# A change to a kernel

A Trainium2 kernel in raw Bass. Each change is traced through the code before it is run; then its result is given, and at the end why.

## The kernel

This version passes the check below. Parts that the changes do not touch are left out, as marked.

~~~python
from contextlib import ExitStack
import concourse.bass as bass
from concourse import mybir
ALU = mybir.AluOpType
ACT = mybir.ActivationFunctionType
X_AXIS = mybir.AxisListType.X
F32 = mybir.dt.float32
BF16 = mybir.dt.bfloat16
I32 = mybir.dt.int32
U32 = mybir.dt.uint32
U16 = mybir.dt.uint16
P = 128
HID = 64
EPS = 1e-5
GT = 8
REC = HID + 4
ROW0, ROW1, PLACE, TYPE = HID, HID + 1, HID + 2, HID + 3
PER_BANK = 512 // REC
def gnn_kernel(nc, x, src, dst, edge_attr, edge_type, W1e, b1e, W2e, b2e, W1n, b1n, W2n, b2n,
               rel_w, rel_root, rel_b, out):
    N = x.shape[0]
    E, ED = edge_attr.shape
    R = rel_w[0].shape[0]
    NB = -(-N // P)
    NP = NB * P
    LAST = N - (NB - 1) * P
    EP = 125
    EC = E // EP
# ... lines 29 to 44 stand in the diff
        def sb(name, shape, dt=F32):
            return ctx.enter_context(nc.sbuf_tensor(name, shape, dt))
        def ps(name, shape, dt=F32):
            return ctx.enter_context(nc.psum_tensor(name, shape, dt))
        def sem(name):
            return ctx.enter_context(nc.semaphore(name))
        ident = sb("ident", [P, P])
        ident_b = sb("ident_b", [P, P], BF16)
        ones = sb("ones", [P, P])
        before = sb("before", [P, P])
        iota_i = sb("iota_i", [P, P], I32)
# ... lines 56 to 66 stand in the diff
        b1e_all = sb("b1e_all", [P, HID])
        w2e = sb("w2e", [HID + 1, P])
        w1n = sb("w1n", [P, HID])
        w2n = sb("w2n", [HID, HID])
# ... lines 71 to 76 stand in the diff
        hn = sb("hn", [P, NB, HID])
        cat = sb("cat", [P, NP])
        dst_terms = sb("dst_terms", [P, BANKS, 512])
        terms_flat = dst_terms[:].rearrange("p a b -> p (a b)")
        deg = sb("deg", [P, 4, NB])
        stat = sb("stat", [P, 4, NB])
        arena1 = sb("arena1", [P, 10240])
        arena2 = sb("arena2", [P, 8 * EC + 1664])
        in_block = arena1[0:EP, 0:NB * EC // 2].bitcast(BF16).rearrange("p (k e) -> p k e", k=NB)
# ... lines 86 to 91 stand in the diff
        block_f, rank, slot_f = (edge_row(k) for k in range(4, 7))
        slot_i = edge_row(7, I32)
# ... lines 94 to 102 stand in the diff
        tiles_end = sb("tiles_end", [P, NB])
        first_slot = sb("first_slot", [P, NB])
        passed = sb("passed", [P, GT, NB - 1])
        off_f = sb("off_f", [P, GT])
        off_i = sb("off_i", [P, GT], I32)
# ... lines 108 to 128 stand in the diff
        def bank_view(t, c, a, b):
            n = len(bank_blocks(c))
            return t[:, c, 0:n * REC].rearrange("p (i w) -> p i w", w=REC)[:, :, a:b]
        pool_step = sem("pool_step")
        consts_made = sem("consts_made")
# ... lines 134 to 136 left out
        rel_in = sem("rel_in")
# ... lines 138 to 140 left out
        dve_step = sem("dve_step")
# ... lines 142 to 144 left out
        src_terms_out = sem("src_terms_out")
# ... lines 146 to 171 left out
        ea_turned = sem("ea_turned")
        ea_t_out = sem("ea_t_out")
        term_e_mm = sem("term_e_mm")
# ... lines 175 to 182 stand in the diff
        onehot_turned = sem("onehot_turned")
        onehot_out = sem("onehot_out")
        onehot_t_out = sem("onehot_t_out")
        terms_gathered = sem("terms_gathered")
        z_ready = sem("z_ready")
# ... lines 188 to 204 stand in the diff
            for t, a in ((dst_i, dst), (src_i, src), (type_i, edge_type)):
                sp.dma_start(t, a.rearrange("(p e) -> p e", p=EP)).then_inc(edges_in, 16)
            sp.wait_ge(zeroed, 1)
            sp.dma_start(xn[:, 0:NB - 1, :],
                         x[0:(NB - 1) * P, :].rearrange("(b p) f -> p b f", p=P)).then_inc(x_in, 16)
            sp.dma_start(xn[0:LAST, NB - 1, :], x[(NB - 1) * P:N, :]).then_inc(x_in, 16)
            attr = edge_attr.rearrange("(p e) f -> p (e f)", p=EP)
            def load_attr(g, s):
                sp.wait_ge(ea_turned, g + 1)
                sp.dma_start(ea[s][:], attr[:, bass.ds(g * P, P)]).then_inc(ea_in[s], 16)
            def store_table0(l):
                sp.wait_ge(src_terms_out, CH * (l + 1))
                sp.dma_start(table0.rearrange("(b p) f -> p b f", p=P), hn[:]).then_inc(table_stored, 16)
            store_table0(0)
            sp.wait_ge(off_ready, 1)
            sp.dma_start(offsets[0:1, :], off_i[0:NG, :]).then_inc(offsets_in, 16)
            with sp.Fori(0, EG // 2) as i:
                for s in range(2):
# ... lines 223 to 228 stand in the diff
                if l >= LAYERS:
                    k = l - LAYERS
# ... lines 231 to 242 stand in the diff
                         hn[:, 0:NB - 1, :]).then_inc(stored, 16)
            sp.dma_start(out[(NB - 1) * P:N, :], hn[0:LAST, NB - 1, :]).then_inc(stored, 16)
            sp.wait_ge(stored, 32)
        @block.gpsimd
        def _(pool):
            pool.memset(ident[:], 0.0).then_inc(pool_step, 1)
# ... lines 249 to 254 stand in the diff
            pool.affine_select(out=before[:], in_=ones[:], compare_op=ALU.is_gt, fill=0.0,
                               base=0, pattern=[[1, P]], channel_multiplier=-1).then_inc(consts_made, 1)
            pool.wait_ge(recs_blank, 16)
            with pool.Fori(0, EG // 2) as i:
                for s in range(2):
                    pool.wait_ge(rec_made, 3 * (2 * i + s) + 9)
                    pool.sem_inc(scatter_go, 1)
                    for j in range(GT):
                        pool.indirect_dma_start(
                            recs, bass.IndirectOffsetOnAxis(ap=addr_out[s][:, j:j + 1].bitcast(U32), axis=0),
                            rec_out[s][:, j, :], None).then_inc(rec_stored[s], 16)
            for l in range(2 * LAYERS):
# ... lines 267 to 281 stand in the diff
        def _(act):
            act.wait_ge(zeroed, 1)
            for i in range(GT):
                act.dma_start(we8[ED * i:ED * (i + 1), i, :], W1e[2 * HID:2 * HID + ED, :]).then_inc(weights_in, 16)
# ... lines 286 to 293 left out
            act.dma_start(b2n_c[:], b2n.rearrange("(f a) -> f a", a=1)).then_inc(weights_in, 16)
            act.dma_start(recs_by_group, no_edge[:].rearrange("p j w -> p (j w)").unsqueeze(1)
                          .to_broadcast([P, NG, GT * REC])).then_inc(recs_blank, 16)
# ... lines 297 to 302 stand in the diff
                    w = P * len(chunk(c))
                    act.wait_ge(turn_mm, CH * t + c + 1)
                    act.copy(cat[0:HID, 512 * c:512 * c + w], work[c % 2][0:HID, 0:w]).then_inc(turn_out, 1)
            def source_terms(l):
                for c in range(CH):
                    n = len(chunk(c))
                    act.wait_ge(term_mm, CH * l + c + 1)
                    act.copy(hn[:, 4 * c:4 * c + n, :],
                             work[c % 4][:, 0:P * n].rearrange("p (b w) -> p b w", b=n)[:, :, 0:HID]
                             ).then_inc(src_terms_out, 1)
            turn_state(0)
            source_terms(0)
            for q in (ea_t_out, onehot_out, onehot_t_out):
                act.sem_inc(q, 2)
            with act.Fori(0, EG // 2) as i:
                for s in range(2):
                    g = 2 * i + s
                    act.wait_ge(ea_turned, done(g))
                    act.wait_ge(term_e_mm, reusable(g))
                    act.copy(ea_t[s][:], work[s][:, 0:EP]).then_inc(ea_t_out, 1)
            for l in range(2 * LAYERS):
                if 0 < l < LAYERS:
                    source_terms(l)
                if l >= LAYERS:
                    k = l - LAYERS
# ... lines 328 to 330 left out
                                       scale=1.0 / HID).then_inc(sd_ready, 1)
                    turn_state(1 + k)
# ... lines 333 to 350 stand in the diff
                        act.wait_ge(mean_turned, CH * l + c + 1)
                        act.copy(mean_t[:, 512 * c:512 * c + w], work[c % 2][0:HID + 1, 0:w]).then_inc(mean_t_out, 1)
                    for c in range(CH):
                        w = P * len(chunk(c))
                        act.wait_ge(agg_mm, CH * l + c + 1)
                        act.copy(cat[HID:P, 512 * c:512 * c + w], work[2 + c % 2][HID:P, 0:w]).then_inc(agg_out, 1)
                    for c in range(CH):
                        w = P * len(chunk(c))
                        act.wait_ge(hidden_mm, CH * l + c + 1)
                        act.activation(hidden[:, 512 * c:512 * c + w], work[c % 2][0:HID, 0:w], ACT.Silu,
                                       bias=b1n_c[:, 0:1]).then_inc(hidden_out, 1)
            act.wait_ge(var_ready, 2)
            act.activation(stat[:, 2, :], stat[:, 1, :], ACT.Sqrt, bias=eps[:, 0:1],
# ... lines 364 to 370 stand in the diff
                    if c >= 2:
                        pe.wait_ge(turn_out, CH * t + c - 1)
                    for m, b in enumerate(chunk(c)):
                        ins = pe.transpose(work[c % 2][0:HID, m * P:(m + 1) * P], nodes[:, b, :], ident[:])
                    ins.then_inc(turn_mm, 1)
            def terms(l):
                for c in range(CH):
                    if c >= 4:
                        pe.wait_ge(src_terms_out, CH * l + c - 3)
                        pe.wait_ge(dst_terms_out, CH * l + c - 3)
                    for m, b in enumerate(chunk(c)):
                        ins = pe.matmul(work[c % 4][:, m * P:(m + 1) * P], cat[0:HID, b * P:(b + 1) * P],
                                        w_ab[:], start=True, stop=True)
                    ins.then_inc(term_mm, 1)
            turn_state(0, xn)
            pe.wait_ge(turn_out, CH)
# ... lines 387 to 389 left out
            pe.wait_ge(src_terms_out, CH)
            pe.wait_ge(dst_terms_out, CH)
# ... lines 392 to 398 stand in the diff
                    g = 2 * i + s
                    pe.wait_ge(ea_in[s], 16 * (i + 1))
                    pe.wait_ge(ea_t_out, reusable(g))
                    pe.transpose(work[s][:, 0:EP], ea[s][:], ident[0:EP, 0:EP]).then_inc(ea_turned, 1)
                    pe.wait_ge(ea_t_out, done(g))
                    pe.wait_ge(rec_made, 3 * g + 1)
                    pe.matmul(work[2 + s][0:EP, :], ea_t[s][:], we8[:].rearrange("p i f -> p (i f)"),
                              start=True, stop=True).then_inc(term_e_mm, 1)
            pe.wait_ge(offsets_in, 16)
            pe.wait_ge(consts_cast, 1)
            pe.wait_ge(rec_made, 3 * EG + 6)
            for l in range(2 * LAYERS):
                if 0 < l < LAYERS:
                    pe.wait_ge(state_ready, CH * l)
                    terms(l)
                if l < LAYERS:
                    pe.wait_ge(src_terms_out, CH * (l + 1))
                    pe.wait_ge(dst_terms_out, CH * (l + 1))
# ... lines 417 to 423 stand in the diff
                                pe.wait_ge(back_out, c - 1)
                            for m, b in enumerate(range(8 * c, min(8 * c + 8, NB))):
                                ins = pe.transpose(work[c % 2][:, m * HID:(m + 1) * HID],
                                                   cat[0:HID, b * P:(b + 1) * P], ident[0:HID, 0:HID])
                            ins.then_inc(back_mm, 1)
# ... lines 429 to 431 left out
                    turn_state(1 + k, x1 if k == 0 else hn)
                    pe.wait_ge(turn_out, CH * (2 + k))
                    for b in range(NB):
                        if b >= 4:
                            pe.wait_ge(y_out, NB * k + b - 3)
                            pe.wait_ge(root_out, NB * k + b - 3)
                        pe.matmul(work[b % 4][:, 0:(R + 1) * HID], cat[0:HID, b * P:(b + 1) * P],
# ... lines 439 to 463 stand in the diff
                    w = REC if l < LAYERS else HID
                    for j in range(GT):
                        ins = pe.matmul(sums[:, bass.ds(off[j], w)], onehot[s][:, j, :], msg[s][:, j, 0:w],
                                        start=False, stop=True, skip_group_check=True)
# ... lines 468 to 474 stand in the diff
                        if c >= 2:
                            pe.wait_ge(mean_t_out, CH * l + c - 1)
                        for m, b in enumerate(chunk(c)):
                            ins = pe.transpose(work[c % 2][0:HID + 1, m * P:(m + 1) * P], mean_n[:, b, :], ident[:])
                        ins.then_inc(mean_turned, 1)
                    for c in range(CH):
                        w = P * len(chunk(c))
                        pe.wait_ge(mean_t_out, CH * l + c + 1)
                        if c >= 2:
                            pe.wait_ge(agg_out, CH * l + c - 1)
                        pe.matmul(work[2 + c % 2][:, 0:w], w2e[:], mean_t[:, 512 * c:512 * c + w],
                                  start=True, stop=True).then_inc(agg_mm, 1)
                    for c in range(CH):
                        w = P * len(chunk(c))
                        pe.wait_ge(agg_out, CH * l + c + 1)
                        if c >= 2:
                            pe.wait_ge(hidden_out, CH * l + c - 1)
                        pe.matmul(work[c % 2][0:HID, 0:w], w1n[:], cat[:, 512 * c:512 * c + w],
                                  start=True, stop=True).then_inc(hidden_mm, 1)
                    for c in range(CH):
                        w = P * len(chunk(c))
                        pe.wait_ge(hidden_out, CH * l + c + 1)
                        if c >= 2:
                            pe.wait_ge(state_ready, CH * l + c - 1)
# ... lines 499 to 501 left out
        def _(dve):
            steps = [0]
            def step(ins):
                steps[0] += 1
                ins.then_inc(dve_step, 1)
                dve.wait_ge(dve_step, steps[0])
            for t in (xn[:, NB - 1, :], we8[:], w2e[:], no_edge[:]):
# ... lines 509 to 511 left out
            dve.memset(ones_e[:], 1.0)
            step(dve.memset(block_step[:], float(REC)))
# ... lines 514 to 523 stand in the diff
                for c in range(CH):
                    dve.wait_ge(src_terms_out, CH * l + c + 1)
                    for m, b in enumerate(chunk(c)):
                        at = REC * (b % PER_BANK)
                        ins = dve.tensor_copy(dst_terms[:, b // PER_BANK, at:at + HID],
                                              work[c % 4][:, m * P + HID:(m + 1) * P])
                    ins.then_inc(dst_terms_out, 1)
            destination_terms(0)
            dve.wait_ge(edges_in, 48)
            step(dve.tensor_scalar(part_i, dst_i, 7, None, ALU.logical_shift_right))
            step(dve.tensor_copy(block_f, part_i))
# ... lines 535 to 540 left out
            for k in range(NB):
                ins = dve.tensor_scalar(in_block[:, k, :], block_f, float(k), None, ALU.is_equal, ALU.add,
                                        accum_out=count[:, k:k + 1])
            ins.then_inc(counted, 1)
# ... lines 545 to 550 left out
            step(dve.tensor_scalar(first_slot[:], first_slot[:], float(P), -1.0, ALU.mult, ALU.add))
            step(dve.tensor_tensor(first_slot[0:EP, :], first_slot[0:EP, :], work[0][0:EP, 0:NB], ALU.add))
            assert steps[0] == RANKED
            step(dve.tensor_tensor(passed[:], tile_f[:].unsqueeze(2).to_broadcast([P, GT, NB - 1]),
                                   tiles_end[:, 0:NB - 1].unsqueeze(1).to_broadcast([P, GT, NB - 1]), ALU.is_ge))
            step(dve.tensor_tensor(passed[:], passed[:],
                                   block_step[:].unsqueeze(1).to_broadcast([P, GT, NB - 1]), ALU.mult))
            step(dve.tensor_reduce(off_f[:], passed[:], X_AXIS, ALU.add))
            dve.tensor_copy(off_i[:], off_f[:]).then_inc(off_ready, 1)
            for k in range(NB):
                step(dve.tensor_tensor_scan(rank, ones_e[0:EP, :], in_block[:, k, :], first_slot[0:EP, k:k + 1],
# ... lines 562 to 572 stand in the diff
                    dve.wait_ge(rec_stored[s], 16 * GT * i)
                dve.tensor_tensor(rec_out[s][:, :, 0:HID],
                                  work[2 + s][0:EP, :].rearrange("p (j f) -> p j f", j=GT),
                                  b1e_all[0:EP, :].unsqueeze(1).to_broadcast([EP, GT, HID]),
                                  ALU.add).then_inc(rec_made, 1)
                dve.tensor_copy(rec_out[s][:, :, HID:REC].bitcast(I32),
                                meta_i[:, bass.ds(GT * g, GT), :]).then_inc(rec_made, 1)
                dve.tensor_copy(addr_out[s][:], addr[:, bass.ds(GT * g, GT)]).then_inc(rec_made, 1)
            dve.sem_inc(rec_made, 6)
            for s in range(2):
                make_records(s, 0, s, True)
# ... lines 584 to 591 stand in the diff
                step(dve.tensor_tensor(v, v, stat[:, 0, :].unsqueeze(2).to_broadcast([P, NB, HID]), ALU.subtract))
                step(dve.tensor_tensor(res[:], v, v, ALU.mult))
                dve.tensor_reduce(stat[:, 1, :], res[:], X_AXIS, ALU.add).then_inc(var_ready, 1)
                dve.wait_ge(sd_ready, t)
                step(dve.reciprocal(stat[:, 3, :], stat[:, 2, :]))
                dve.tensor_tensor(res[:], v, stat[:, 3, :].unsqueeze(2).to_broadcast([P, NB, HID]),
                                  ALU.mult).then_inc(normed, 1)
            for l in range(2 * LAYERS):
                if 0 < l < LAYERS:
                    destination_terms(l)
                if l >= LAYERS:
                    k = l - LAYERS
                    if k == 0:
                        for c in range(-(-NB // 8)):
                            n = min(8, NB - 8 * c)
                            dve.wait_ge(back_mm, c + 1)
                            dve.tensor_tensor(v[:, 8 * c:8 * c + n, :],
                                              work[c % 2][:, 0:n * HID].rearrange("p (b f) -> p b f", b=n),
# ... lines 610 to 661 stand in the diff
                        bs = bank_blocks(c)
                        ins = dve.tensor_reduce(deg[:, 0, bs[0]:bs[-1] + 1], bank_view(sums_v, c, HID, REC),
                                                X_AXIS, ALU.add)
                    step(ins)
                    dve.tensor_scalar(mean_n[:, :, HID], deg[:, 0, :], 1.0, None, ALU.min)
                    step(dve.tensor_scalar(deg[:, 1, :], deg[:, 0, :], 1.0, None, ALU.max))
                    step(dve.reciprocal(deg[:, 2, :], deg[:, 1, :]))
                    for c in range(BANKS):
                        bs = bank_blocks(c)
                        ins = dve.tensor_tensor(mean_n[:, bs[0]:bs[-1] + 1, 0:HID], bank_view(sums_v, c, 0, HID),
                                                deg[:, 2, bs[0]:bs[-1] + 1].unsqueeze(2)
                                                .to_broadcast([P, len(bs), HID]), ALU.mult)
                        if l == LAYERS - 1:
                            ins = dve.tensor_scalar(bank_view(dst_terms, c, HID, REC), bank_view(sums_v, c, HID, REC),
                                                    1.0, None, ALU.max)
                    if l == LAYERS - 1:
                        step(ins)
                        for c in range(BANKS):
                            ins = dve.reciprocal(bank_view(dst_terms, c, HID, REC), bank_view(dst_terms, c, HID, REC))
                    ins.then_inc(mean_ready, 1)
                    for c in range(CH):
                        w = P * len(chunk(c))
                        dve.wait_ge(delta_mm, CH * l + c + 1)
                        at = cat[0:HID, 512 * c:512 * c + w]
                        dve.scalar_tensor_tensor(out=at, in0=work[2 + c % 2][0:HID, 0:w], scalar=b2n_c[:, 0:1],
                                                 in1=at, op0=ALU.add, op1=ALU.add).then_inc(state_ready, 1)
                else:
                    to = v if k == LAYERS - 1 else hn[:]
                    for c in range(BANKS):
                        bs = bank_blocks(c)
                        ins = dve.tensor_tensor(to[:, bs[0]:bs[-1] + 1, :], bank_view(sums_v, c, 0, HID),
                                                root[:, bs[0]:bs[-1] + 1, :], ALU.add)
                    step(ins)
                    if k < LAYERS - 1:
                        dve.tensor_scalar(hn[:], hn[:], 0.0, None, ALU.max).then_inc(layer_out, 1)
# ... lines 697 to 718 left out
~~~

## The check

Each version is built for the chip and then run in the instruction-level simulator with its race detector on. The run must end, and the outputs must be finite and agree with the reference within bounds. A version can fail by a data race, a semaphore race, a deadlock, NaN or inf, wrong values, a read of memory that it has not written, or a refusal by the build. The simulator fills memory that was never written with NaN and refuses most reads of bytes that still belong to an earlier tile.

## Change 1, to the kernel above

~~~diff
--- before.py
+++ after.py
@@ -29,16 +29,19 @@
     EG = EC // GT
     TILES = (E + NB * (P - 1)) // P
     NG = -(-TILES // GT)
-    PAIRS = NG // 2
+    QUADS = NG // 4
+    GP = GT - 1
     LAST_TILES = TILES - (NG - 1) * GT
     BANKS = -(-NB // PER_BANK)
     CH = -(-NB // 4)
     LAYERS = 3
-    assert EP * EC == E and EG % 2 == 0 and NG % 2 == 1 and GT * ED == P and R == 4
+    assert EP * EC == E and EG % 2 == 0 and NG % 4 == 1 and GT * ED == P and R == 4
     recs = nc.dram_tensor("recs", [NG * GT * P, REC], F32, kind="Internal").ap()
     table0 = nc.dram_tensor("table0", [NP, HID], F32, kind="Internal").ap()
     table1 = nc.dram_tensor("table1", [NP * R, HID], F32, kind="Internal").ap()
+    src_rows = nc.dram_tensor("src_rows", [NG, P], F32, kind="Internal").ap()
     recs_by_group = recs.rearrange("(g p j) w -> p g (j w)", p=P, j=GT)
+    last_tile_src = recs.rearrange("(g p j) w -> g p j w", p=P, j=GT)[:, :, GT - 1, ROW0:ROW0 + 1]
     def chunk(c):
         return range(4 * c, min(4 * c + 4, NB))
     with ExitStack() as ctx:
@@ -56,11 +59,12 @@
         iota_b = sb("iota_b", [P, P], BF16)
         iota_r = sb("iota_r", [P, R])
         tile_i = sb("tile_i", [P, GT], I32)
+        node_i = sb("node_i", [P, NB], I32)
+        node_f = sb("node_f", [P, NB])
         tile_f = sb("tile_f", [P, GT])
         block_step = sb("block_step", [P, NB - 1])
         zeros_b = sb("zeros_b", [P, 512], BF16)
         ones_e = sb("ones_e", [P, EC], BF16)
-        no_edge = sb("no_edge", [P, GT, REC])
         eps = sb("eps", [P, 1])
         we8 = sb("we8", [P, GT, HID])
         w_ab = sb("w_ab", [HID, 2 * HID])
@@ -71,6 +75,7 @@
         b1n_c = sb("b1n_c", [HID, 1])
         b2n_c = sb("b2n_c", [HID, 1])
         w_rel = [sb(f"w_rel{l}", [HID, R + 1, HID]) for l in range(LAYERS)]
+        w_twice = [sb(f"w_twice{l}", [P, R, HID]) for l in range(LAYERS)]
         b_rel = [sb(f"b_rel{l}", [P, HID]) for l in range(LAYERS)]
         xn = sb("xn", [P, NB, HID])
         x1 = sb("x1", [P, NB, HID])
@@ -86,6 +91,7 @@
         y_rows = arena1[:, 0:NB * R * HID].rearrange("p (b w) -> p b w", b=NB)
         root = arena1[:, NB * R * HID:NB * (R + 1) * HID].rearrange("p (b w) -> p b w", b=NB)
         v = arena1[:, NB * (R + 1) * HID:NB * (R + 2) * HID].rearrange("p (b w) -> p b w", b=NB)
+        weight = arena2[:, 0:NG * GT * R].rearrange("p (t r) -> p t r", r=R)
         def edge_row(k, dt=F32):
             return arena2[0:EP, k * EC:(k + 1) * EC].bitcast(dt)
         src_i, dst_i, type_i, part_i = (edge_row(k, I32) for k in range(4))
@@ -94,9 +100,14 @@
         mean_t = arena2[0:HID + 1, 0:NP]
         hidden = arena2[0:HID, NP:2 * NP]
         mean_n = arena2[:, 2 * NP:2 * NP + NB * (HID + 1)].rearrange("p (b w) -> p b w", b=NB)
-        meta = sb("meta", [EP, EC, 4])
-        meta_i = meta[:].bitcast(I32)
-        addr = sb("addr", [EP, EC], I32)
+        arena3 = sb("arena3", [P, 4 * EC])
+        meta = arena3[0:EP, :].rearrange("p (e w) -> p e w", w=4)
+        meta_i = meta.bitcast(I32)
+        src_onehot = [arena3[:, s * NB * P // 2:(s + 1) * NB * P // 2].bitcast(BF16)
+                      .rearrange("p (b e) -> p b e", b=NB) for s in range(2)]
+        arena4 = sb("arena4", [P, NB * 3 * HID // 2])
+        addr = arena4[0:EP, 0:EC].bitcast(I32)
+        src_split = arena4[:].bitcast(BF16).rearrange("p (b k f) -> p b k f", b=NB, k=3)
         count = sb("count", [EP, NB])
         tiles_i = sb("tiles_i", [P, NB], I32)
         tiles_f = sb("tiles_f", [P, NB])
@@ -108,21 +119,28 @@
         offsets = sb("offsets", [1, NG * GT], I32)
         ea = [sb(f"ea{s}", [EP, P]) for s in range(2)]
         ea_t = [sb(f"ea_t{s}", [P, EP]) for s in range(2)]
-        rec_out = [sb(f"rec_out{s}", [EP, GT, REC]) for s in range(2)]
         addr_out = [sb(f"addr_out{s}", [EP, GT], I32) for s in range(2)]
-        rec_in = [sb(f"rec_in{s}", [P, GT, REC]) for s in range(2)]
-        rows = [sb(f"rows{s}", [P, GT, HID]) for s in range(2)]
+        rec_in = [sb(f"rec_in{s}", [P, GT, REC]) for s in range(4)]
+        src_in = [sb(f"src_in{s}", [P, P], I32) for s in range(4)]
+        src_cols = sb("src_cols", [NG, P])
+        rows = [sb(f"rows{s}", [P, GP, HID]) for s in range(2)]
+        src_row = [sb(f"src_row{s}", [P, HID]) for s in range(2)]
+        src_t = [sb(f"src_t{s}", [P, 2, P]) for s in range(2)]
+        by_type = [sb(f"by_type{s}", [P, R, HID]) for s in range(2)]
         onehot_b = [sb(f"onehot_b{s}", [P, GT, P], BF16) for s in range(2)]
         onehot = [sb(f"onehot{s}", [P, GT, P]) for s in range(2)]
         onehot_t = [sb(f"onehot_t{s}", [P, GT, P]) for s in range(2)]
         z = [sb(f"z{s}", [P, GT, HID]) for s in range(2)]
         msg = [sb(f"msg{s}", [P, GT, REC]) for s in range(2)]
+        rec_out = [msg[s][0:EP, :, :] for s in range(2)]
+        no_edge = rec_in[3]
         is_type = [sb(f"is_type{s}", [P, GT, R]) for s in range(2)]
         share = [sb(f"share{s}", [P, GT]) for s in range(2)]
         sums = ps("sums", [P, BANKS * 512])
         sums_v = sums[:].rearrange("p (a b) -> p a b", a=BANKS)
         work = [ps(f"work{k}", [P, 512]) for k in range(4)]
-        turned = [work[s][:].bitcast(BF16) for s in range(2)]
+        turned = work[0][:].bitcast(BF16)
+        src_ps = work[1]
         gathered_ps = [work[2 + s] for s in range(2)]
         def bank_blocks(c):
             return range(PER_BANK * c, min(PER_BANK * c + PER_BANK, NB))
@@ -175,8 +193,15 @@
         rec_made = sem("rec_made")
         scatter_go = sem("scatter_go")
         rec_stored = [sem(f"rec_stored{s}") for s in range(2)]
-        rec_loaded = [sem(f"rec_loaded{s}") for s in range(2)]
+        rec_loaded = [sem(f"rec_loaded{s}") for s in range(4)]
         rec_used = sem("rec_used")
+        split_step = sem("split_step")
+        split_ready = sem("split_ready")
+        src_cols_in = sem("src_cols_in")
+        src_rows_stored = sem("src_rows_stored")
+        src_onehot_made = sem("src_onehot_made")
+        src_gathered = sem("src_gathered")
+        src_out = sem("src_out")
         gather_go = sem("gather_go")
         rows_in = [sem(f"rows_in{s}") for s in range(2)]
         onehot_made = sem("onehot_made")
@@ -188,17 +213,27 @@
         msg_ready = sem("msg_ready")
         summed = sem("summed")
         share_step = sem("share_step")
-        def done(n):
-            return n + 3
+        def done(n, start=2):
+            return n + 1 + start
         def reusable(n):
             return n + 1
-        USES = [PAIRS + 1, PAIRS]
-        ROWS_LAYER = [16 * (GT * PAIRS + LAST_TILES), 16 * GT * PAIRS]
+        RECS = 4
+        USES = [QUADS + 1, QUADS, QUADS, QUADS]
+        ROWS_LAYER = [16 * (GP * 2 * QUADS + LAST_TILES), 16 * GP * 2 * QUADS]
+        def rows_landed(l, i, u, nt):
+            return ROWS_LAYER[u % 2] * l + 16 * GP * (2 * i + u // 2) + 16 * nt
         def groups(eng, body):
-            with eng.Fori(0, PAIRS) as i:
-                body(i, 0, GT)
-                body(i, 1, GT)
-            body(PAIRS, 0, LAST_TILES)
+            with eng.Fori(0, QUADS) as i:
+                for u in range(4):
+                    body(i, u, GP)
+            body(QUADS, 0, LAST_TILES)
+        def staged_groups(eng, ahead, body):
+            ahead(0, 0)
+            with eng.Fori(0, QUADS) as i:
+                for u in range(4):
+                    ahead(i + (u + 1) // 4, (u + 1) % 4)
+                    body(i, u, GP)
+            body(QUADS, 0, LAST_TILES)
         block = ctx.enter_context(nc.Block())
         @block.sync
         def _(sp):
@@ -223,6 +258,10 @@
                     load_attr(2 * i + s, s)
             for s in range(2):
                 sp.wait_ge(rec_stored[s], 16 * GT * (EG // 2))
+            sp.dma_start(src_cols[:].unsqueeze(2), last_tile_src, allow_slow_non_contiguous=True).then_inc(src_cols_in, 16)
+            sp.wait_ge(src_cols_in, 16)
+            sp.dma_start(src_rows, src_cols[:]).then_inc(src_rows_stored, 16)
+            sp.wait_ge(src_rows_stored, 16)
             for l in range(2 * LAYERS):
                 if 0 < l < LAYERS:
                     store_table0(l)
@@ -231,12 +270,14 @@
                     sp.wait_ge(y_out, NB * (k + 1))
                     sp.dma_start(table1.rearrange("(b p r) f -> p b (r f)", p=P, r=R),
                                  y_rows).then_inc(table_stored, 16)
-                def load_group(i, s, nt, l=l):
-                    n = l * NG + 2 * i + s
-                    sp.wait_ge(rec_used, reusable(n))
-                    sp.dma_start(rec_in[s][:].rearrange("p j w -> p (j w)"),
-                                 recs_by_group[:, bass.ds(2 * i + s, 1), :].rearrange("p a w -> p (a w)")
-                                 ).then_inc(rec_loaded[s], 16)
+                def load_group(i, u, nt, l=l):
+                    g = 4 * i + u
+                    sp.wait_ge(rec_used, done(l * NG + g - 4, RECS))
+                    sp.dma_start(rec_in[u][:].rearrange("p j w -> p (j w)"),
+                                 recs_by_group[:, bass.ds(g, 1), :].rearrange("p a w -> p (a w)")
+                                 ).then_inc(rec_loaded[u], 16)
+                    sp.dma_start(src_in[u][:].bitcast(F32), src_rows[bass.ds(g, 1), :].to_broadcast([P, P])
+                                 ).then_inc(rec_loaded[u], 16)
                 groups(sp, load_group)
             sp.wait_ge(normed, 2)
             sp.dma_start(out[0:(NB - 1) * P, :].rearrange("(b p) f -> p b f", p=P),
@@ -249,6 +290,7 @@
             pool.memset(ones[:], 1.0).then_inc(pool_step, 1)
             pool.iota(iota_i[:], [[1, P]], base=0, channel_multiplier=0).then_inc(consts_made, 1)
             pool.iota(tile_i[:], [[1, GT]], base=0, channel_multiplier=GT).then_inc(consts_made, 1)
+            pool.iota(node_i[:], [[P, NB]], base=0, channel_multiplier=1).then_inc(consts_made, 1)
             pool.wait_ge(pool_step, 2)
             pool.affine_select(out=ident[:], in_=ident[:], compare_op=ALU.not_equal, fill=1.0,
                                base=0, pattern=[[-1, P]], channel_multiplier=1).then_inc(consts_made, 1)
@@ -267,15 +309,16 @@
                 pool.wait_ge(table_stored, 16 * (l + 1))
                 table = table0 if l < LAYERS else table1
                 field = ROW0 if l < LAYERS else ROW1
-                def gather(i, s, nt, l=l):
-                    n = l * NG + 2 * i + s
-                    pool.wait_ge(rec_used, reusable(n))
-                    pool.wait_ge(rec_loaded[s], 16 * (l * USES[s] + i + 1))
+                def gather(i, u, nt, l=l):
+                    n = l * NG + 4 * i + u
+                    s = u % 2
+                    pool.wait_ge(rec_used, done(n - 2, RECS))
+                    pool.wait_ge(rec_loaded[u], 32 * (l * USES[u] + i + 1))
                     pool.sem_inc(gather_go, 1)
                     for j in range(nt):
                         pool.indirect_dma_start(
                             rows[s][:, j, :], None, table,
-                            bass.IndirectOffsetOnAxis(ap=rec_in[s][:, j, field:field + 1].bitcast(U32), axis=0)
+                            bass.IndirectOffsetOnAxis(ap=rec_in[u][:, j, field:field + 1].bitcast(U32), axis=0)
                         ).then_inc(rows_in[s], 16)
                 groups(pool, gather)
         @block.scalar
@@ -297,6 +340,9 @@
             for l in range(LAYERS):
                 act.dma_start(w_rel[l][:, 0:R, :], rel_w[l].rearrange("r i o -> i r o")).then_inc(rel_in, 16)
                 act.dma_start(w_rel[l][:, R, :], rel_root[l]).then_inc(rel_in, 16)
+                for h in range(2):
+                    act.dma_start(w_twice[l][HID * h:HID * (h + 1), :, :],
+                                  rel_w[l].rearrange("r i o -> i r o")).then_inc(rel_in, 16)
                 act.dma_start(b_rel[l][:], rel_b[l].partition_broadcast(P)).then_inc(rel_in, 16)
             def turn_state(t):
                 for c in range(CH):
@@ -333,18 +379,28 @@
                     for b in range(NB):
                         act.wait_ge(rel_mm, NB * k + b + 1)
                         act.copy(y_rows[:, b, :], work[b % 4][:, 0:R * HID]).then_inc(y_out, 1)
-                def edge_group(i, s, nt, l=l):
-                    n = l * NG + 2 * i + s
+                def one_hots(i, u, l=l):
+                    n = l * NG + 4 * i + u
+                    s = u % 2
                     act.wait_ge(onehot_made, done(n))
                     act.wait_ge(summed, reusable(n))
                     act.copy(onehot[s][:], onehot_b[s][:]).then_inc(onehot_out, 1)
-                    act.wait_ge(onehot_turned, done(n))
-                    act.wait_ge(terms_gathered, reusable(n))
-                    act.copy(onehot_t[s][:].rearrange("p j n -> p (j n)"), turned[s]).then_inc(onehot_t_out, 1)
+                    if l <= LAYERS:
+                        act.wait_ge(onehot_turned, done(n))
+                        act.wait_ge(terms_gathered, reusable(n))
+                        act.copy(onehot_t[s][:].rearrange("p j n -> p (j n)"), turned).then_inc(onehot_t_out, 1)
+                def messages(i, u, nt, l=l):
+                    n = l * NG + 4 * i + u
+                    s = u % 2
+                    if l >= LAYERS:
+                        act.wait_ge(src_gathered, done(n))
+                        act.wait_ge(terms_gathered, reusable(n))
+                        act.copy(src_t[s][:, 0, :], src_ps[:, 0:P])
+                        act.copy(src_t[s][0:HID, 1, :], src_ps[0:HID, P:2 * P]).then_inc(src_out, 1)
                     if l < LAYERS:
                         act.wait_ge(z_ready, done(n))
                         act.activation(msg[s][:, :, 0:HID], z[s][:], ACT.Silu).then_inc(msg_ready, 1)
-                groups(act, edge_group)
+                staged_groups(act, one_hots, messages)
                 if l < LAYERS:
                     for c in range(CH):
                         w = P * len(chunk(c))
@@ -364,7 +420,7 @@
                            scale=1.0 / HID).then_inc(sd_ready, 1)
         @block.tensor
         def _(pe):
-            pe.wait_ge(consts_made, 4)
+            pe.wait_ge(consts_made, 5)
             pe.wait_ge(x_in, 32)
             def turn_state(t, nodes):
                 for c in range(CH):
@@ -392,7 +448,7 @@
             pe.matmul(work[0][0:EP, 0:NB], before[0:EP, 0:EP], count[:], start=True, stop=True)
             pe.matmul(work[1][:, 0:NB], ones[0:EP, :], count[:], start=True, stop=True).then_inc(count_mm, 1)
             pe.wait_ge(dve_step, RANKED)
-            for q in (ea_turned, term_e_mm, onehot_turned, terms_gathered, summed):
+            for q in (ea_turned, term_e_mm, onehot_turned, src_gathered, terms_gathered, summed):
                 pe.sem_inc(q, 2)
             with pe.Fori(0, EG // 2) as i:
                 for s in range(2):
@@ -417,7 +473,7 @@
                 if l >= LAYERS:
                     k = l - LAYERS
                     if k == 0:
-                        pe.wait_ge(rel_in, 16 * 3 * LAYERS)
+                        pe.wait_ge(rel_in, 16 * 5 * LAYERS)
                         pe.wait_ge(state_ready, CH * LAYERS)
                         for c in range(-(-NB // 8)):
                             if c >= 2:
@@ -439,25 +495,55 @@
                                   w_rel[k][:].rearrange("i r o -> i (r o)"), start=True, stop=True).then_inc(rel_mm, 1)
                     pe.wait_ge(y_out, NB * (k + 1))
                     pe.wait_ge(root_out, NB * (k + 1))
+                pe.wait_ge(split_ready, l + 1)
                 for a in range(BANKS):
                     pe.matmul(sums_v[:, a, :], zeros_b[:, 0:P], zeros_b[:], start=True, stop=True)
-                def edge_group(i, s, nt, l=l):
-                    g = 2 * i + s
+                def turn_one_hots(i, u, l=l):
+                    n = l * NG + 4 * i + u
+                    s = u % 2
+                    if l > LAYERS:
+                        return
+                    pe.wait_ge(onehot_made, done(n))
+                    pe.wait_ge(onehot_t_out, done(n - 1))
+                    for j in range(GT):
+                        ins = pe.transpose(turned[:, j * P:(j + 1) * P], onehot_b[s][:, j, :], ident_b[:])
+                    ins.then_inc(onehot_turned, 1)
+                def gather_and_sum(i, u, nt, l=l):
+                    g = 4 * i + u
                     n = l * NG + g
-                    regs = [pe.alloc_register(f"off{l}_{s}_{nt}_{j}") for j in range(GT)]
+                    s = u % 2
+                    pe.wait_ge(src_onehot_made, done(n))
+                    pe.wait_ge(src_out, done(n - 1))
+                    if l < LAYERS:
+                        for b in range(NB):
+                            ins = pe.matmul(src_ps[:, 0:3 * HID], src_onehot[s][:, b, :],
+                                            src_split[:, b, :, :].rearrange("p k f -> p (k f)"),
+                                            start=(b == 0), stop=(b == NB - 1))
+                    else:
+                        for b in range(NB):
+                            pe.matmul(src_ps[:, 0:P], src_split[:, b, 0:2, :].rearrange("p k f -> p (k f)"),
+                                      src_onehot[s][:, b, :], start=(b == 0), stop=(b == NB - 1))
+                        for b in range(NB):
+                            ins = pe.matmul(src_ps[0:HID, P:2 * P], src_split[:, b, 2, :],
+                                            src_onehot[s][:, b, :], start=(b == 0), stop=(b == NB - 1))
+                    ins.then_inc(src_gathered, 1)
+                    regs = [pe.alloc_register(f"off{l}_{u}_{nt}_{j}") for j in range(GT)]
                     pe.load(regs, offsets[0:1, bass.ds(GT * g, GT)])
                     off = [pe.snap(r, min_val=0, max_val=512 * (BANKS - 1) + REC * (PER_BANK - 1)) for r in regs]
-                    pe.wait_ge(onehot_made, done(n))
-                    pe.wait_ge(onehot_t_out, reusable(n))
-                    for j in range(GT):
-                        ins = pe.transpose(turned[s][:, j * P:(j + 1) * P], onehot_b[s][:, j, :], ident_b[:])
-                    ins.then_inc(onehot_turned, 1)
-                    pe.wait_ge(onehot_t_out, done(n))
                     pe.wait_ge(z_ready, reusable(n))
-                    a, w = (0, HID) if l < LAYERS else (HID, R)
-                    for j in range(GT):
-                        ins = pe.matmul(gathered_ps[s][:, j * w:(j + 1) * w], onehot_t[s][:, j, :],
-                                        terms_flat[:, bass.ds(off[j] + a, w)], start=True, stop=True)
+                    if l <= LAYERS:
+                        pe.wait_ge(onehot_t_out, done(n))
+                        a, w = (0, HID) if l < LAYERS else (HID, R)
+                        for j in range(GT):
+                            ins = pe.matmul(gathered_ps[s][:, j * w:(j + 1) * w], onehot_t[s][:, j, :],
+                                            terms_flat[:, bass.ds(off[j] + a, w)], start=True, stop=True)
+                    if l >= LAYERS:
+                        k = l - LAYERS
+                        pe.wait_ge(src_out, done(n))
+                        pe.matmul(gathered_ps[s][:, R * HID:2 * R * HID], src_t[s][:, 0, :],
+                                  w_twice[k][:].rearrange("i r o -> i (r o)"), start=True, stop=False)
+                        ins = pe.matmul(gathered_ps[s][:, R * HID:2 * R * HID], src_t[s][0:HID, 1, :],
+                                        w_rel[k][:, 0:R, :].rearrange("i r o -> i (r o)"), start=False, stop=True)
                     ins.then_inc(terms_gathered, 1)
                     pe.wait_ge(onehot_out, done(n))
                     pe.wait_ge(msg_ready, done(n))
@@ -468,7 +554,7 @@
                     ins.then_inc(summed, 1)
                     for r in regs:
                         pe.free_register(r)
-                groups(pe, edge_group)
+                staged_groups(pe, turn_one_hots, gather_and_sum)
                 if l < LAYERS:
                     pe.wait_ge(mean_ready, l + 1)
                     for c in range(CH):
@@ -514,10 +600,11 @@
             for b in range(PER_BANK - 1, NB - 1, PER_BANK):
                 dve.memset(block_step[:, b:b + 1], float(512 - REC * (PER_BANK - 1)))
             dve.memset(no_edge[:, :, PLACE:TYPE + 1], -1.0).then_inc(zeroed, 1)
-            dve.wait_ge(consts_made, 4)
+            dve.wait_ge(consts_made, 5)
             dve.tensor_copy(iota_b[:], iota_i[:])
             dve.tensor_copy(iota_r[:], iota_i[:, 0:R])
             dve.tensor_copy(tile_f[:], tile_i[:])
+            dve.tensor_copy(node_f[:], node_i[:])
             dve.tensor_copy(ident_b[:], ident[:]).then_inc(consts_cast, 1)
             dve.wait_ge(consts_cast, 1)
             def destination_terms(l):
@@ -562,11 +649,11 @@
                                             ALU.mult, ALU.add))
                 step(dve.copy_predicated(slot_f, in_block[:, k, :].bitcast(U16), rank))
             step(dve.tensor_copy(slot_i, slot_f))
-            step(dve.tensor_scalar(addr[:], slot_i, ((1 << 21) - 1) & ~(GT * P - 1), None, ALU.bitwise_and))
+            step(dve.tensor_scalar(addr, slot_i, ((1 << 21) - 1) & ~(GT * P - 1), None, ALU.bitwise_and))
             step(dve.tensor_scalar(part_i, slot_i, P - 1, 3, ALU.bitwise_and, ALU.logical_shift_left))
-            step(dve.tensor_tensor(addr[:], addr[:], part_i, ALU.bitwise_or))
+            step(dve.tensor_tensor(addr, addr, part_i, ALU.bitwise_or))
             step(dve.tensor_scalar(part_i, slot_i, 7, GT - 1, ALU.logical_shift_right, ALU.bitwise_and))
-            step(dve.tensor_tensor(addr[:], addr[:], part_i, ALU.bitwise_or))
+            step(dve.tensor_tensor(addr, addr, part_i, ALU.bitwise_or))
             def make_records(g, i, s, first):
                 dve.wait_ge(term_e_mm, done(g))
                 if not first:
@@ -584,8 +671,15 @@
             with dve.Fori(1, EG // 2) as i:
                 for s in range(2):
                     make_records(2 * i + s, i, s, False)
-            for q in (rec_used, onehot_made, z_ready, msg_ready):
+            for q in (onehot_made, src_onehot_made, src_out, z_ready, msg_ready):
                 dve.sem_inc(q, 2)
+            dve.sem_inc(rec_used, RECS)
+            def split(nodes):
+                step(dve.tensor_copy(src_split[:, :, 0, :], nodes))
+                step(dve.tensor_tensor(v, nodes, src_split[:, :, 0, :], ALU.subtract))
+                step(dve.tensor_copy(src_split[:, :, 1, :], v))
+                step(dve.tensor_tensor(v, v, src_split[:, :, 1, :], ALU.subtract))
+                dve.tensor_copy(src_split[:, :, 2, :], v).then_inc(split_ready, 1)
             def norm(t, res):
                 step(dve.tensor_reduce(stat[:, 0, :], v, X_AXIS, ALU.add))
                 step(dve.tensor_scalar(stat[:, 0, :], stat[:, 0, :], 1.0 / HID, None, ALU.mult))
@@ -610,52 +704,83 @@
                                               xn[:, 8 * c:8 * c + n, :], ALU.add).then_inc(back_out, 1)
                         dve.wait_ge(back_out, -(-NB // 8))
                         norm(1, x1)
-                        dve.wait_ge(rel_in, 16 * 3 * LAYERS)
+                        dve.wait_ge(rel_in, 16 * 5 * LAYERS)
                     for b in range(NB):
                         dve.wait_ge(y_out, NB * k + b + 1)
                         dve.tensor_tensor(root[:, b, :], work[b % 4][:, R * HID:(R + 1) * HID], b_rel[k][:],
                                           ALU.add).then_inc(root_out, 1)
-                def edge_group(i, s, nt, l=l):
-                    n = l * NG + 2 * i + s
-                    rec = rec_in[s]
-                    dve.wait_ge(rec_loaded[s], 16 * (l * USES[s] + i + 1))
-                    dve.wait_ge(onehot_turned, reusable(n))
+                dve.wait_ge(src_terms_out, CH * min(l + 1, LAYERS))
+                split(hn[:] if l != LAYERS else x1[:])
+                def one_hots(i, u, l=l):
+                    n = l * NG + 4 * i + u
+                    s = u % 2
+                    rec = rec_in[u]
+                    dve.wait_ge(rec_loaded[u], 32 * (l * USES[u] + i + 1))
+                    if l <= LAYERS:
+                        dve.wait_ge(onehot_turned, reusable(n))
                     dve.wait_ge(onehot_out, reusable(n))
                     for j in range(GT):
                         ins = dve.tensor_scalar(onehot_b[s][:, j, :], iota_b[:], rec[:, j, PLACE:PLACE + 1], None,
                                                 ALU.is_equal)
                     ins.then_inc(onehot_made, 1)
+                    dve.wait_ge(src_gathered, reusable(n))
+                    dve.tensor_tensor(src_onehot[s], src_in[u][:].unsqueeze(1).to_broadcast([P, NB, P]),
+                                      node_f[:].unsqueeze(2).to_broadcast([P, NB, P]),
+                                      ALU.is_equal).then_inc(src_onehot_made, 1)
+                def messages(i, u, nt, l=l):
+                    n = l * NG + 4 * i + u
+                    s = u % 2
+                    rec = rec_in[u]
                     types = rec[:, :, TYPE:TYPE + 1].to_broadcast([P, GT, R])
                     type_row = iota_r[:].unsqueeze(1).to_broadcast([P, GT, R])
                     dve.wait_ge(summed, reusable(n))
                     if l < LAYERS:
                         dve.tensor_tensor(msg[s][:, :, HID:REC], type_row, types, ALU.is_equal)
-                        dve.wait_ge(rows_in[s], ROWS_LAYER[s] * l + 16 * GT * i + 16 * nt)
+                        dve.wait_ge(src_gathered, done(n))
+                        dve.tensor_reduce(src_row[s][:], src_ps[:, 0:3 * HID].rearrange("p (k f) -> p f k", k=3),
+                                          X_AXIS, ALU.add).then_inc(src_out, 1)
+                        dve.wait_ge(rows_in[s], rows_landed(l, i, u, nt))
                         dve.wait_ge(msg_ready, reusable(n))
-                        dve.tensor_tensor(z[s][:], rows[s][:], rec[:, :, 0:HID], ALU.add).then_inc(rec_used, 1)
+                        dve.tensor_tensor(z[s][:, 0:GP, :], rows[s][:], rec[:, 0:GP, 0:HID], ALU.add)
+                        dve.wait_ge(src_out, done(n))
+                        dve.tensor_tensor(z[s][:, GP, :], src_row[s][:], rec[:, GP, 0:HID],
+                                          ALU.add).then_inc(rec_used, 1)
                         dve.wait_ge(terms_gathered, done(n))
-                        dve.wait_ge(rec_used, done(n))
+                        dve.wait_ge(rec_used, done(n, RECS))
                         dve.tensor_tensor(z[s][:], z[s][:], gathered_ps[s][:].rearrange("p (j f) -> p j f", j=GT),
                                           ALU.add).then_inc(z_ready, 1)
                     else:
-                        m = n - LAYERS * NG
-                        dve.tensor_tensor(is_type[s][:], type_row, types, ALU.is_equal).then_inc(share_step, 1)
-                        dve.wait_ge(share_step, 3 * m + 1)
-                        dve.wait_ge(terms_gathered, done(n))
-                        dve.tensor_tensor(is_type[s][:], is_type[s][:],
-                                          gathered_ps[s][:, 0:GT * R].rearrange("p (j r) -> p j r", j=GT),
-                                          ALU.mult).then_inc(share_step, 1)
-                        dve.wait_ge(share_step, 3 * m + 2)
-                        dve.tensor_reduce(share[s][:], is_type[s][:], X_AXIS, ALU.add).then_inc(share_step, 1)
-                        dve.wait_ge(share_step, 3 * m + 3)
-                        dve.sem_inc(z_ready, 1)
-                        dve.wait_ge(rows_in[s], ROWS_LAYER[s] * l + 16 * GT * i + 16 * nt)
-                        dve.tensor_tensor(msg[s][:, :, 0:HID], rows[s][:],
-                                          share[s][:].unsqueeze(2).to_broadcast([P, GT, HID]),
+                        k = l - LAYERS
+                        m = 4 * (n - LAYERS * NG)
+                        slots = weight[:, bass.ds(GT * (n - l * NG), GT), :]
+                        last = weight[:, bass.ds(GT * (n - l * NG) + GP, 1), :].rearrange("p a r -> p (a r)")
+                        if k == 0:
+                            dve.tensor_tensor(is_type[s][:], type_row, types, ALU.is_equal).then_inc(share_step, 1)
+                            dve.wait_ge(share_step, m + 1)
+                            dve.wait_ge(terms_gathered, done(n))
+                            dve.tensor_tensor(slots, is_type[s][:],
+                                              gathered_ps[s][:, 0:GT * R].rearrange("p (j r) -> p j r", j=GT),
+                                              ALU.mult).then_inc(share_step, 1)
+                        else:
+                            dve.wait_ge(terms_gathered, done(n))
+                            dve.sem_inc(share_step, 2)
+                        dve.wait_ge(share_step, m + 2)
+                        dve.tensor_tensor(by_type[s][:],
+                                          gathered_ps[s][:, R * HID:2 * R * HID].rearrange("p (r f) -> p r f", r=R),
+                                          last.unsqueeze(2).to_broadcast([P, R, HID]),
+                                          ALU.mult).then_inc(z_ready, 1)
+                        dve.tensor_reduce(share[s][:], slots, X_AXIS, ALU.add).then_inc(share_step, 1)
+                        dve.wait_ge(z_ready, done(n))
+                        dve.tensor_reduce(msg[s][:, GP, 0:HID], by_type[s][:].rearrange("p r f -> p f r"),
+                                          X_AXIS, ALU.add).then_inc(share_step, 1)
+                        dve.wait_ge(share_step, m + 3)
+                        dve.wait_ge(rows_in[s], rows_landed(l, i, u, nt))
+                        dve.tensor_tensor(msg[s][:, 0:GP, 0:HID], rows[s][:],
+                                          share[s][:, 0:GP].unsqueeze(2).to_broadcast([P, GP, HID]),
                                           ALU.mult).then_inc(msg_ready, 1)
                         dve.wait_ge(msg_ready, done(n))
                         dve.sem_inc(rec_used, 1)
-                groups(dve, edge_group)
+                staged_groups(dve, one_hots, messages)
                 dve.wait_ge(summed, done(l * NG + NG - 1))
                 if l < LAYERS:
                     for c in range(BANKS):
~~~

### Trace

1. Hunks in order.
   - Sizes: `QUADS`, `GP = 7`, assert `NG % 4 == 1`; DRAM `src_rows`, view `last_tile_src`.
   - SBUF: `node_i/node_f`, `w_twice`, `weight` in `arena2`, `src_onehot` over `meta`, `src_split` over `addr`, four `rec_in`/`src_in`, `rec_out` over `msg`, `no_edge` over `rec_in[3]`.
   - PSUM: `turned` = `work[0]`, `src_ps` = `work[1]`.
   - Semaphores: new `src_*` and `split_*`, `done(n, start)`, `RECS`, `staged_groups`.
   - SP: builds `src_rows`, loads in pairs. Pool: one iota more, gathers of 7. ACT, PE and DVE: bodies split into ahead and main parts, with the last tile's source rows gathered by one-hot matmul.

2. Sizes. N and E are not printed. The fixed arenas fit NB=25, EC=800 (an inference): EG=100, TILES=806, NG=101, QUADS=25, LAST_TILES=6. `arena3` is 3200 elements and two `src_onehot` need NB·128=3200. `arena4` is 2400 ≥ 800. `weight` needs 3232 of 8064. `src_cols` has 101 partitions. LAST_TILES=6 fits the 7 columns of `rows`. With these sizes, the shapes hold.

3. SBUF space. In bytes per partition: arenas 40960+32256+12800+9600=95616; xn, x1, hn, cat, dst_terms 40192; w_rel, w_twice, b_rel 7680; group buffers (rec_in 8704, src_in 2048, src_cols 512, rows 3584, src_row 512, src_t 2048, by_type 2048, one-hots 20480, z 4096, msg 4352, is_type 256) 48640; offsets, ea, ea_t, passed about 6000; constants and small tensors about 10000. That is near 208100 against about 208 KiB, the usable figure the Trainium skill gives on its SBUF page. Some small sizes rest on inferred EC, so this leaves a little risk.

4. Is the constant count right? Pool increments `consts_made` for iota_i, tile_i, node_i, ident and before: 5, matching both printed waits. `rel_in` gets w_rel, root, two halves and bias: 5 per layer, matching `16 * 5 * LAYERS`.

5. Aliases. `no_edge` is read by the `recs_blank` DMA; Pool waits `recs_blank` before scattering, and SP loads `rec_in[3]` only after `rec_stored`. `rec_out` is read by the scatter; DVE writes `msg` after `rec_loaded`, issued after `rec_stored`. `meta` and `addr` are last read by DVE itself. `v` overlaps `in_block`, read only by earlier DVE work. `weight` is written at l=3, after mean_t and hidden have fed state_ready. All close.

6. `rec_used` starts at 4. SP waits `done(n - 4, RECS)` = n+1: n=0 needs 1; n=4 needs 5, so group 0 has finished. Does the layer change break it? n=100 and n=101 both use slot 0, and n=101 needs only 102, which group 97 gives. However SP first passes `store_table0(l)` or `y_out`, both reached only after the previous layer's sums and DVE's last `rec_used`. Closed. Pool needs n+3, with `table_stored` giving the same barrier for `rows[0]`.

7. `rec_loaded[u]` takes two DMAs of 16; waits ask 32·(l·USES+i+1). USES is 26,25,25,25. The next pair for a slot issues only after `rec_used` of its old group, which itself follows DVE's wait and the landed Pool gather. No partial mixture can satisfy a wait.

8. Rows count. For s=0, i=25, u=0: 16·7·50+16·6, equal to `ROWS_LAYER[0]`. For u=2, i=0: 16·7+16·7, the second group of that slot. Right. In the last group `rows[0][:, 6]` holds old finite data; PLACE is -1, so its one-hot is zero.

9. Deadlock? Order on DVE: ahead(n+1), main(n). On PE: turn(n+1), sum(n). On ACT: one_hots(n+1), messages(n).
   - DVE ahead(n+1) needs turned, onehot_out and src_gathered of n-1, all from earlier trips.
   - PE turn(n+1) needs onehot_t_out of n, from ACT's preceding ahead.
   - ACT ahead(n+1) needs summed n-1, and PE runs sum(n-1) before turn(n+1).
   - PE sum(n) at l>=3 needs src_out(n), which ACT messages(n) gives after src_gathered(n).
   - Start: `src_out` 2 meets done(-1)=2; `onehot_t_out` 2 meets done(-1)=2. Tail: i=24, u=3 stages (25,0).
   
   No cycle.

10. Bank use. `src_ps` is rewritten after `src_out` n-1; ACT's increment is on its second copy, behind the first in its FIFO. `turned` is rewritten after `onehot_t_out` n-1. In `gathered_ps` at l=3 the later `start=True` clears only bits; the 32 earlier columns keep data, as the Trainium skill's PSUM page says. In `src_ps` the second accumulation starts only after the first one's matmuls. At layer edges PE has waited src_terms_out/dst_terms_out or y_out/root_out.

11. Values. Three bf16 parts in `split` recover about 24 bits. At l<3, three 64-column parts are reduced over k. At l>=3, src_t rows 0-127 hold parts 0 and 1, multiplied by `w_twice`; part 2 uses `w_rel[k][:, 0:R]`. `by_type` weights each relation by the tile-7 weights and sums over r, equal to the selected row1 gather times share. `weight` filled at k=0 is reused at k>0. ROW0 is an integer viewed I32 and compared with `node_f`.

12. Split hazards. At l=3 it reads `x1` just after `norm` with no direct wait, but the y_out chain passes through PE's turn of x1 (its normed wait lies in left-out lines 429-431) and rel_mm. For l=4,5, `hn` follows layer_out through y_out. `src_split` is rewritten after DVE's `summed` wait for the whole preceding layer. PE waits `split_ready` l+1.

13. `share_step` makes four per group: k=0 gives 1+1+1+1; k>0 gives 2+1+1. The wait m+3 covers share; the msg reduce, m+4, precedes the msg_ready instruction in DVE's strict FIFO. DVE waits msg_ready before the next sem_inc of 2, so the counts do not mix. `by_type` is guarded by z_ready done(n).

14. Forecast: every traced alias and count closes. The riskiest new access is the reload of `rec_in[0]` and `src_in[0]` across a layer edge, closed by `store_table0(l)` / `sp.wait_ge(y_out, NB * (k + 1))`. Residual risk lies in SBUF space and in builder acceptance of the strided source DMA. A pass is expected.

Verdict before the run: it passes the check (chance of passing: 80 in 100).

### Result

The version failed with a data race.

~~~text
RaceCondition: Single-core race (core 0)
WRITE(arena4) without proper synchronization with prior op READ(arena4) which is DVE instruction #438, but this WRITE is only synchronized with DVE instructions through #435.
Prior Instruction I-7604 : DVE TensorCopy out=[dt.int32@addr_out0_set:[[8, 125], [1, 8]]] in=[dt.int32@arena4_set:R[DVE_tmp_7605][[2400, 125], [1, 8]]]  update:S[rec_made]++1
Current Instruction I-7635 : DVE TensorCopy wait:S[src_terms_out]>=7 out=[dt.bfloat16@arena4_set:[[4800, 128], [192, 25], [1, 64]]] in=[dt.float32@hn_set:[[1600, 128], [1, 1600]]]  update:S[dve_step]++1
~~~

## Trying a fix

Instruction I-7604 is the `addr_out` copy in `make_records`; it reads `addr` in `arena4` and increments `rec_made`. I-7635 is the first copy of `split` at l = 0, writing `src_split` over the same bytes. Its wait on `src_terms_out` reaches DVE only through #435, while the read is #438, and no DVE wait covers that `rec_made` increment. The change set this off by placing `src_split` over `addr`; step 5 took program order on one engine as enough. A repair that keeps `src_split` over `addr` must complete every record copy before the first write. The counter receives 6 plus 3 for each of EG groups. One wait for `3 * EG + 6`, after the record loop, does this. It also covers `meta`, which `src_onehot` overwrites, although `rec_loaded` already orders that pair.

~~~diff
--- before.py
+++ after.py
@@ -675,4 +675,5 @@
                 dve.sem_inc(q, 2)
             dve.sem_inc(rec_used, RECS)
+            dve.wait_ge(rec_made, 3 * EG + 6)
             def split(nodes):
                 step(dve.tensor_copy(src_split[:, :, 0, :], nodes))
~~~

The full count includes the last `addr` read, so `split` starts only after it. PE already waits for the same total, and nothing increments `rec_made` later, so neither a missing count nor a semaphore race is expected. The records need only PE and scatter progress that does not depend on `split`, so no cycle appears. No space is added. The remaining risk is a second fault that this early race hid in the layer loops or in the values. Chance of passing: 84 in 100.

The patched version passed the check.

The pass confirms that waiting for the full `rec_made` count closes the reported pair, and the check finds no second fault; the version was not run on a chip. The patch cures the fault. It gives up only the overlap of the last record copies with the start of `split`. The wait could also stand just before the first `split`. "Its wait on `src_terms_out` reaches DVE only through #435" is false: `source_terms(0)` gave that count before the record loop, so the bound comes from earlier waits.

## Why change 1 failed

The rule, from the message, is that DVE program order alone does not order a read before a later write to the same bytes. A wait that shows the read complete, or an explicit drain, must stand between them. Before the change `addr` had its own tensor, and nothing overwrote it.

Harm on a chip is unclear: the Trainium skill gives VectorE a strict FIFO, but says an instruction that is not held can start before the drain ends. Its measured same-engine failures are reads after writes.

The trace in hindsight. Step 5 went wrong. It closed `meta` and `addr` with "are last read by DVE itself", without looking for a completed wait. The code marks the need: `step` follows each instruction with `dve.wait_ge(dve_step, steps[0])`, while the `addr` copy only does `.then_inc(rec_made, 1)`.

The same step is right in outcome for `meta`, for another reason. The first `src_onehot` write follows `rec_loaded`, hence `rec_stored`, hence Pool's `pool.wait_ge(rec_made, 3 * (2 * i + s) + 9)`, which covers each group's third copy. `split` runs before `rec_loaded`, so that chain comes too late for `addr`. The patched version waits for the same final count on DVE itself.

Step 12 examined `split` for later layers and the reuse of `src_split`; it never asked about the first write at l=0 over `addr`. Step 14's "every traced alias and count closes" repeats the error of step 5.

To carry over. When a change lays a new buffer over an old one, find for the first new write a wait that shows the old buffer's last read complete; even when both instructions are on VectorE, a wait or an explicit drain is needed.
